# A change to a kernel

A Trainium2 kernel in raw Bass. Each change is traced through the code before it is run; then its result is given, and at the end why.

## The inputs

The reference program's inputs, by name, type and shape:

~~~text
r_dense_x: float32 [512, 128]
ids: int32 [512, 26]
tbl_0: float32 [1250, 128]
tbl_1: float32 [12500, 128]
tbl_2: float32 [1250, 128]
tbl_3: float32 [1000, 128]
tbl_4: float32 [1250, 128]
tbl_5: float32 [1250, 128]
tbl_6: float32 [125000, 128]
tbl_7: float32 [12500, 128]
tbl_8: float32 [1250, 128]
tbl_9: float32 [1000, 128]
tbl_10: float32 [1000, 128]
tbl_11: float32 [1250, 128]
tbl_12: float32 [1000, 128]
tbl_13: float32 [12500, 128]
tbl_14: float32 [12500, 128]
tbl_15: float32 [12500, 128]
tbl_16: float32 [12500, 128]
tbl_17: float32 [1250, 128]
tbl_18: float32 [12500, 128]
tbl_19: float32 [12500, 128]
tbl_20: float32 [1250, 128]
tbl_21: float32 [1250, 128]
tbl_22: float32 [1000, 128]
tbl_23: float32 [1250, 128]
tbl_24: float32 [1250, 128]
tbl_25: float32 [1000, 128]
W_top1: float32 [479, 512]
b_top1: float32 [512]
W_top2: float32 [512, 256]
b_top2: float32 [256]
W_top3: float32 [256, 1]
~~~

## The kernel

This version passes the check below.

~~~python
from contextlib import ExitStack
import concourse.bass as bass
from concourse import mybir
F32 = mybir.dt.float32
F32R = mybir.dt.float32r
I32 = mybir.dt.int32
ALU = mybir.AluOpType
ACT = mybir.ActivationFunctionType
P = 128
TILES = 4
BATCH = TILES * P
FIELDS = 26
SLOTS = FIELDS + 1
D = 128
VOCAB = [1250, 12500, 1250, 1000, 1250, 1250, 125000, 12500, 1250, 1000, 1000, 1250, 1000,
         12500, 12500, 12500, 12500, 1250, 12500, 12500, 1250, 1250, 1000, 1250, 1250, 1000]
EARLY_FIELDS = [3, 9, 10, 12, 22]
LATE_FIELDS = [25, 0, 2, 4]
ONEHOT_FIELDS = EARLY_FIELDS + LATE_FIELDS
GATHER_FIELDS = [f for f in range(FIELDS) if f not in ONEHOT_FIELDS]
SLOT_FIELDS = EARLY_FIELDS + [FIELDS] + LATE_FIELDS + GATHER_FIELDS
NE = len(EARLY_FIELDS)
NL = len(LATE_FIELDS)
NO = len(ONEHOT_FIELDS)
NG = len(GATHER_FIELDS)
DENSE = NE
KNOWN = NO + 1
ROWS = 125
CHUNKS = [VOCAB[f] // ROWS for f in ONEHOT_FIELDS]
CHUNK0 = [sum(CHUNKS[:i]) for i in range(NO)]
MAX_CHUNKS = max(CHUNKS)
HELD = 4
MADE = 3
GROUP_SIZES = [4, 4, 4, 3, 2]
GROUPS = [range(sum(GROUP_SIZES[:i]), sum(GROUP_SIZES[:i + 1])) for i in range(len(GROUP_SIZES))]
NGROUPS = len(GROUPS)
HALF_GROUPS = [range(2), range(2, NGROUPS)]
HALVES = [slice(0, GROUPS[1].stop), slice(GROUPS[1].stop, NG)]
JQ = P // 4
QB = JQ // 2
H1 = 512
H2 = 256
N1 = H1 // P
N2 = H2 // P
PACKS = [
    (1, 0, [(2, 2, 13)]),
    (2, 0, [(4, 4, 6), (1, 0, 2), (0, 1, 2)]),
    (26, 24, [(0, 1, 2)]),
    (4, 0, [(8, 8, 3), (1, 0, 4), (0, 1, 4)]),
    (8, 0, [(1, 0, 8), (0, 1, 8)]),
    (24, 16, [(1, 0, 3), (0, 1, 8)]),
    (16, 0, [(1, 0, 11), (0, 1, 16)]),
]
def pack_order():
    order = []
    for g0, f0, dims in PACKS:
        box = [(f0, g0)]
        for step_g, step_f, count in dims:
            box = [(f + n * step_f, g + n * step_g) for f, g in box for n in range(count)]
        order += box
    return order
PAIRS = SLOTS * (SLOTS - 1) // 2
assert sorted(pack_order()) == [(f, g) for f in range(SLOTS) for g in range(f + 1, SLOTS)]
PAIR_CHUNKS = -(-PAIRS // P)
LATE_AFTER = {"gram": [NE], "pairs": [NE + 1], "layer1": [NE + 2, NE + 3]}
MAKE_BEFORE = {"dots": [NE, NE + 1], "pairs_t": [NE + 2], "h1": [NE + 3]}
TURN_AFTER = {1: ["late"], 2: [0, 1], 3: [2], 4: [3, 4]}
WX_AFTER, W1_AFTER, W2_AFTER = HELD, NE + 1, NE + 3
RELOAD_AFTER = {NE + 1: 0, NE + 2: 1}
START_GROUPS = [3, 4]
NEXT_AFTER = {"gram": [0], "pairs": [1], "layer1": [2]}
def slot(i):
    return i if i < NE else i + 1
def build(nc, ids_gather, ids_late_in, ids_onehot, x, tables, w1, b1, w2, b2, w3, out):
    with ExitStack() as ctx:
        def sb(name, shape, dt=F32):
            return ctx.enter_context(nc.sbuf_tensor(name, shape, dt))
        def sem(name):
            return ctx.enter_context(nc.semaphore(name))
        ident = sb("ident", [P, P])
        zeros = sb("zeros", [P, P])
        row_ids = sb("row_ids", [P, 2, MAX_CHUNKS])
        ids_now = sb("ids_now", [P, NG], I32)
        ids_late = sb("ids_late", [P, NL], I32)
        ids_wide = sb("ids_wide", [P, HELD, BATCH], I32)
        table = sb("table", [P, HELD, MAX_CHUNKS, D])
        high = sb("high", [P, HELD, MAX_CHUNKS, D], F32R)
        low = sb("low", [P, MADE, MAX_CHUNKS, D], F32R)
        onehot = sb("onehot", [P, MADE, MAX_CHUNKS, BATCH], F32R)
        rows = sb("rows", [P, NG, D])
        rows_late = sb("rows_late", [P, NL, D])
        x_rows = sb("x_rows", [P, TILES, D])
        known = sb("known", [P, KNOWN, BATCH])
        vecs = sb("vecs", [P, P, SLOTS])
        dots = sb("dots", [P, SLOTS, 32])
        pairs = sb("pairs", [P, PAIR_CHUNKS * P])
        pairs_t = sb("pairs_t", [P, PAIR_CHUNKS, P])
        w1_sb = sb("w1_sb", [P, PAIR_CHUNKS + 1, H1])
        w2_sb = sb("w2_sb", [P, N1, H2])
        w3_sb = sb("w3_sb", [P, N2])
        b1_sb = sb("b1_sb", [P, N1])
        b2_sb = sb("b2_sb", [P, N2])
        h1 = sb("h1", [P, N1, P])
        h2 = sb("h2", [P, N2, P])
        y = sb("y", [1, BATCH])
        turn_ps = ctx.enter_context(nc.psum_tensor("turn_ps", [P, 2, 512], F32))
        look_ps = ctx.enter_context(nc.psum_tensor("look_ps", [P, 2, 512], F32))
        gram_ps = ctx.enter_context(nc.psum_tensor("gram_ps", [P, 2, 512], F32))
        mlp_ps = ctx.enter_context(nc.psum_tensor("mlp_ps", [P, 2, 512], F32))
        ids_landed = [sem("ids_landed_a"), sem("ids_landed_b")]
        ids_late_landed = sem("ids_late_landed")
        wide_landed = [sem(f"wide_landed{i}") for i in range(NO)]
        x_landed = sem("x_landed")
        table_landed = [sem(f"table_landed{i}") for i in range(NO)]
        wx_landed, w1_landed, w2_landed, small_landed = sem("wx_landed"), sem("w1_landed"), sem("w2_landed"), sem("small_landed")
        rows_landed = [sem(f"rows_landed{g}") for g in range(NGROUPS)]
        rows_late_landed = sem("rows_late_landed")
        group_begun = sem("group_begun")
        blank = sem("blank")
        consts_ready = sem("consts_ready")
        zeros_ready = sem("zeros_ready")
        high_ready = sem("high_ready")
        low_ready = sem("low_ready")
        onehot_ready = sem("onehot_ready")
        turned = sem("turned")
        turn_saved = sem("turn_saved")
        looked = sem("looked")
        look_saved = sem("look_saved")
        known_placed = sem("known_placed")
        gram_done = sem("gram_done")
        dots_ready = sem("dots_ready")
        pairs_packed = sem("pairs_packed")
        pairs_turned = sem("pairs_turned")
        pairs_saved = [sem("pairs_saved_dve"), sem("pairs_saved_act")]
        h1_done = sem("h1_done")
        h1_saved = [sem("h1_saved_dve"), sem("h1_saved_act")]
        h2_done = sem("h2_done")
        h2_saved = [sem("h2_saved_dve"), sem("h2_saved_act")]
        y_done = sem("y_done")
        y_saved = sem("y_saved")
        out_landed = sem("out_landed")
        ids_tiles = ids_gather.rearrange("(t p) f -> t p f", p=P)
        h_cols = [slice(n * P, (n + 1) * P) for n in range(4)]
        def samples(i):
            return slice(0 if i < NE else P, BATCH)
        def table_of(i):
            return table[0:ROWS, i % HELD, 0:CHUNKS[i], :]
        def high_of(i):
            return high[0:ROWS, i % HELD, 0:CHUNKS[i], :]
        def low_of(i):
            return low[0:ROWS, i % MADE, 0:CHUNKS[i], :]
        def table_dma(eng, i):
            eng.dma_start(table_of(i), tables[ONEHOT_FIELDS[i]].rearrange("(p k) d -> p k d", p=ROWS)
                          ).then_inc(table_landed[i], 16)
        def wide_dma(eng, i):
            eng.dma_start(ids_wide[:, i % HELD, :],
                          ids_onehot[i * BATCH:(i + 1) * BATCH].rearrange("(o n) -> o n", o=1)
                          .to_broadcast([P, BATCH])).then_inc(wide_landed[i], 16)
        block = ctx.enter_context(nc.Block())
        @block.sync
        def _(sp):
            def reload_ids(t, h):
                for g in HALF_GROUPS[h]:
                    sp.wait_ge(rows_landed[g], t * (16 * len(GROUPS[g])) + 16 * len(GROUPS[g]))
                sp.dma_start(ids_now[:, HALVES[h]], ids_tiles[t + 1, :, HALVES[h]]).then_inc(ids_landed[h], 16)
            sp.dma_start(ids_late[:], ids_late_in).then_inc(ids_late_landed, 16)
            table_dma(sp, 0)
            for h in range(2):
                sp.dma_start(ids_now[:, HALVES[h]], ids_tiles[0, :, HALVES[h]]).then_inc(ids_landed[h], 16)
            for i in range(1, HELD):
                wide_dma(sp, i)
                table_dma(sp, i)
            sp.dma_start(b1_sb[:], b1).then_inc(small_landed, 16)
            sp.dma_start(b2_sb[:], b2).then_inc(small_landed, 16)
            sp.dma_start(w3_sb[:], w3).then_inc(small_landed, 16)
            for i in range(HELD, NO):
                sp.wait_ge(onehot_ready, CHUNK0[i - HELD + 1])
                wide_dma(sp, i)
                sp.wait_ge(low_ready, i - HELD + 1)
                table_dma(sp, i)
                if i in RELOAD_AFTER:
                    reload_ids(0, RELOAD_AFTER[i])
                if i == WX_AFTER:
                    sp.dma_start(w1_sb[:, PAIR_CHUNKS, :], w1[:, PAIR_CHUNKS * H1:]).then_inc(wx_landed, 16)
                if i == W1_AFTER:
                    sp.dma_start(w1_sb[:, 0:PAIR_CHUNKS, :].rearrange("p c n -> p (c n)"), w1[:, 0:PAIR_CHUNKS * H1]
                                 ).then_inc(w1_landed, 16)
                if i == W2_AFTER:
                    sp.dma_start(w2_sb[:], w2.rearrange("(n p) m -> p n m", p=P)).then_inc(w2_landed, 16)
            with sp.Fori(1, TILES - 1) as t:
                for h in range(2):
                    reload_ids(t, h)
            sp.wait_ge(y_saved, TILES)
            sp.dma_start(out.rearrange("b o -> o b"), y[:]).then_inc(out_landed, 16)
            sp.wait_ge(out_landed, 16)
        @block.gpsimd
        def _(pool):
            nc.gpsimd.memset(ident[:], 0.0).then_inc(blank, 1)
            pool.wait_ge(blank, 1)
            nc.gpsimd.affine_select(out=ident[:], in_=ident[:], compare_op=ALU.not_equal, fill=1.0, base=0,
                                    pattern=[[-1, P]], channel_multiplier=1).then_inc(consts_ready, 1)
            for i, n in enumerate((8, 10)):
                nc.gpsimd.iota(row_ids[:, i, 0:n], pattern=[[1, n]], base=0, channel_multiplier=n,
                               allow_small_or_imprecise_dtypes=True).then_inc(consts_ready, 1)
            def gather_tile(t, first):
                for h in range(2):
                    pool.wait_ge(ids_landed[h], t * 16 + 16)
                    for g in HALF_GROUPS[h]:
                        if not first:
                            pool.wait_ge(turned, t * NGROUPS + (g + 3 - NGROUPS))
                            pool.sem_inc(group_begun, 1)
                        for i in GROUPS[g]:
                            nc.gpsimd.indirect_dma_start(
                                rows[:, i, :], None, tables[GATHER_FIELDS[i]],
                                bass.IndirectOffsetOnAxis(ap=ids_now[:, i:i + 1], axis=0)
                            ).then_inc(rows_landed[g], 16)
            pool.wait_ge(ids_late_landed, 16)
            for i in range(NL):
                nc.gpsimd.indirect_dma_start(
                    rows_late[:, i, :], None, tables[LATE_FIELDS[i]],
                    bass.IndirectOffsetOnAxis(ap=ids_late[:, i:i + 1], axis=0)).then_inc(rows_late_landed, 16)
            gather_tile(0, True)
            with pool.Fori(1, TILES) as t:
                gather_tile(t, False)
        @block.tensor
        def _(pe):
            def look_up(i):
                if i >= 2:
                    pe.wait_ge(look_saved, i - 1)
                pe.wait_ge(high_ready, i + 1)
                products = [(part[:, k, :], k) for part in (high_of(i), low_of(i)) for k in range(CHUNKS[i])]
                for n, (rows_of_table, k) in enumerate(products):
                    if n < CHUNKS[i]:
                        pe.wait_ge(onehot_ready, CHUNK0[i] + k + 1)
                    elif n == CHUNKS[i]:
                        pe.wait_ge(low_ready, i + 1)
                    mm = nc.tensor.matmul(look_ps[:, i % 2, samples(i)], rows_of_table,
                                          onehot[0:ROWS, i % MADE, k, samples(i)],
                                          start=(n == 0), stop=(n == len(products) - 1))
                mm.then_inc(looked, 1)
            def turn_group(t, u):
                pe.wait_ge(turn_saved, t * NGROUPS + (u + 1))
                pe.wait_ge(rows_landed[u], t * (16 * len(GROUPS[u])) + 16 * len(GROUPS[u]))
                for n, i in enumerate(GROUPS[u]):
                    mm = nc.tensor.transpose(turn_ps[:, u % 2, n * P:(n + 1) * P], rows[:, i, :], ident[:])
                mm.then_inc(turned, 1)
            pe.wait_ge(zeros_ready, 1)
            for b in range(2):
                for q in range(0, QB, 4):
                    nc.tensor.matmul(gram_ps[:, b, q * SLOTS:(q + 4) * SLOTS], zeros[:], zeros[:, 0:4 * SLOTS],
                                     start=True, stop=True)
            pe.wait_ge(consts_ready, 3)
            pe.wait_ge(x_landed, 16)
            for i in range(TILES):
                mm = nc.tensor.transpose(turn_ps[:, 0, i * P:(i + 1) * P], x_rows[:, i, :], ident[:])
            mm.then_inc(turned, 1)
            for i in range(NE):
                look_up(i)
                for u in TURN_AFTER.get(i, []):
                    if u == "late":
                        pe.wait_ge(rows_late_landed, 16 * NL)
                        for n in range(NL):
                            mm = nc.tensor.transpose(turn_ps[:, 1, n * P:(n + 1) * P], rows_late[:, n, :], ident[:])
                        mm.then_inc(turned, 1)
                    else:
                        turn_group(0, u)
            def between(t, step, first, last):
                if not last:
                    for u in NEXT_AFTER[step]:
                        turn_group(t + 1, u)
                if first:
                    for i in LATE_AFTER.get(step, []):
                        look_up(i)
            def layer2(done):
                for b in range(2):
                    pe.wait_ge(h1_saved[b], done)
                for m in range(N2):
                    for n in range(N1):
                        mm = nc.tensor.matmul(look_ps[:, m, 0:P], w2_sb[:, n, m * P:(m + 1) * P],
                                              h1[:, n, :], start=(n == 0), stop=(n == N1 - 1))
                mm.then_inc(h2_done, 1)
            def layer3(done):
                for b in range(2):
                    pe.wait_ge(h2_saved[b], done)
                for m in range(N2):
                    mm = nc.tensor.matmul(look_ps[0:1, 1, P:2 * P], w3_sb[:, m:m + 1], h2[:, m, :],
                                          start=(m == 0), stop=(m == N2 - 1))
                mm.then_inc(y_done, 1)
            def tile(t, first, last):
                if not first:
                    for u in START_GROUPS:
                        turn_group(t, u)
                if not first:
                    for b in range(2):
                        pe.wait_ge(h1_saved[b], t)
                for n in range(N1):
                    nc.tensor.matmul(mlp_ps[:, n // 2, h_cols[n % 2]], w1_sb[:, PAIR_CHUNKS, n * P:(n + 1) * P],
                                     known[:, DENSE, bass.ts(t, P)], start=(n % 2 == 0), stop=False,
                                     skip_group_check=True)
                pe.wait_ge(known_placed, t + 1)
                pe.wait_ge(turn_saved, t * NGROUPS + NGROUPS + 2)
                for b in range(2):
                    for q in range(QB):
                        for j in range(4):
                            v = vecs[:, j * JQ + b * QB + q, :]
                            mm = nc.tensor.matmul(gram_ps[32 * j:32 * j + SLOTS, b, q * SLOTS:(q + 1) * SLOTS],
                                                  v, v, start=True, stop=True)
                mm.then_inc(gram_done, 1)
                if not first:
                    layer2(t)
                between(t, "gram", first, last)
                pe.wait_ge(pairs_packed, t + 1)
                for c in range(PAIR_CHUNKS):
                    mm = nc.tensor.transpose(gram_ps[:, c // 2, (c % 2) * P:(c % 2 + 1) * P],
                                             pairs[:, c * P:(c + 1) * P], ident[:])
                mm.then_inc(pairs_turned, 1)
                between(t, "pairs", first, last)
                if not first:
                    layer3(t)
                if first:
                    pe.wait_ge(w1_landed, 16)
                for b in range(2):
                    pe.wait_ge(pairs_saved[b], t + 1)
                for n in range(N1):
                    for c in range(PAIR_CHUNKS):
                        mm = nc.tensor.matmul(mlp_ps[:, n // 2, h_cols[n % 2]], w1_sb[:, c, n * P:(n + 1) * P],
                                              pairs_t[:, c, :], start=False, stop=(c == PAIR_CHUNKS - 1),
                                              skip_group_check=True)
                mm.then_inc(h1_done, 1)
                between(t, "layer1", first, last)
            pe.wait_ge(wx_landed, 16)
            tile(0, True, False)
            pe.wait_ge(look_saved, NO)
            pe.wait_ge(w2_landed, 16)
            pe.wait_ge(small_landed, 48)
            with pe.Fori(1, TILES - 1) as t:
                tile(t, False, False)
            tile(TILES - 1, False, True)
            layer2(TILES)
            layer3(TILES)
        @block.vector
        def _(dve):
            copy = nc.vector.tensor_copy
            def make_look_up(i):
                dve.wait_ge(wide_landed[i], 16)
                if i >= MADE:
                    dve.wait_ge(looked, i - MADE + 1)
                for k in range(CHUNKS[i]):
                    nc.vector.tensor_scalar(onehot[:, i % MADE, k, samples(i)], ids_wide[:, i % HELD, samples(i)],
                                            row_ids[:, (CHUNKS[i] - 8) // 2, k:k + 1], None, ALU.is_equal
                                            ).then_inc(onehot_ready, 1)
                dve.wait_ge(high_ready, i + 1)
                nc.vector.tensor_tensor(low_of(i), table_of(i), high_of(i).bitcast(F32), ALU.subtract
                                        ).then_inc(low_ready, 1)
            def late_look_ups(step):
                for i in MAKE_BEFORE.get(step, []):
                    make_look_up(i)
            nc.vector.memset(zeros[:], 0.0).then_inc(zeros_ready, 1)
            nc.vector.memset(pairs[:, PAIRS:], 0.0)
            dve.wait_ge(consts_ready, 3)
            for i in range(NE):
                make_look_up(i)
            def save_h2(done):
                dve.wait_ge(h2_done, done)
                nc.vector.tensor_scalar(h2[:, 0, :], look_ps[:, 0, 0:P], b2_sb[:, 0:1], 0.0, ALU.add,
                                        ALU.max).then_inc(h2_saved[0], 1)
            def tile(t, first, last):
                if first:
                    late_look_ups("dots")
                dve.wait_ge(gram_done, t + 1)
                nc.vector.transpose(dots[:], gram_ps[:, :, 0:QB * SLOTS].rearrange("p h (q g) -> p g h q", g=SLOTS)
                                    ).then_inc(dots_ready, 1)
                dve.wait_ge(dots_ready, t + 1)
                at = 0
                for g, f, dims in PACKS:
                    n = 1
                    for _, _, count in dims:
                        n *= count
                    src = bass.AP(tensor=dots[:].tensor, offset=g * 32 + f,
                                  ap=[[SLOTS * 32, P]] + [[32 * step_g + step_f, count]
                                                          for step_g, step_f, count in dims])
                    names = "abc"[:len(dims)]
                    dst = pairs[:, at:at + n]
                    if len(dims) > 1:
                        dst = dst.rearrange(f"p ({' '.join(names)}) -> p {' '.join(names)}",
                                            **{x: d[2] for x, d in zip(names, dims)})
                    ins = copy(dst, src)
                    at += n
                ins.then_inc(pairs_packed, 1)
                if first:
                    late_look_ups("pairs_t")
                else:
                    save_h2(t)
                dve.wait_ge(pairs_turned, t + 1)
                copy(pairs_t[:, 0:2, :], gram_ps[:, 0, 0:2 * P].rearrange("p (c b) -> p c b", c=2)
                     ).then_inc(pairs_saved[0], 1)
                if first:
                    late_look_ups("h1")
                dve.wait_ge(h1_done, t + 1)
                for n in range(2):
                    ins = nc.vector.tensor_scalar(h1[:, n, :], mlp_ps[:, 0, h_cols[n]], b1_sb[:, n:n + 1],
                                                  0.0, ALU.add, ALU.max)
                ins.then_inc(h1_saved[0], 1)
            dve.wait_ge(small_landed, 48)
            tile(0, True, False)
            with dve.Fori(1, TILES - 1) as t:
                tile(t, False, False)
            tile(TILES - 1, False, True)
            save_h2(TILES)
        @block.scalar
        def _(act):
            copy = nc.scalar.copy
            wide_dma(act, 0)
            act.dma_start(x_rows[:], x.rearrange("(t p) d -> p t d", p=P)).then_inc(x_landed, 16)
            def spread(bank, n):
                return bank[:, 0:n * P].rearrange("p (s b) -> p b s", b=P)
            def make_high(i):
                act.wait_ge(table_landed[i], 16)
                if i >= HELD:
                    act.wait_ge(looked, i - HELD + 1)
                copy(high_of(i), table_of(i)).then_inc(high_ready, 1)
            def save_look_up(i):
                act.wait_ge(looked, i + 1)
                copy(known[:, slot(i), samples(i)], look_ps[:, i % 2, samples(i)]).then_inc(look_saved, 1)
            def place(t, slots):
                return copy(vecs[:, :, slots], known[:, slots, bass.ts(t, P)].rearrange("p s b -> p b s"))
            def save_group(t, u):
                act.wait_ge(turned, t * NGROUPS + (u + 3))
                copy(vecs[:, :, KNOWN + GROUPS[u].start:KNOWN + GROUPS[u].stop],
                     spread(turn_ps[:, u % 2, :], len(GROUPS[u]))).then_inc(turn_saved, 1)
            make_high(0)
            act.wait_ge(turned, 1)
            copy(known[:, DENSE, :], turn_ps[:, 0, :]).then_inc(turn_saved, 1)
            make_high(1)
            for i in range(NE):
                make_high(i + 2)
                if i == NE - 1:
                    act.wait_ge(look_saved, NE - 1)
                    place(0, slice(0, NE - 1))
                save_look_up(i)
                for u in TURN_AFTER.get(i, []):
                    if u == "late":
                        act.wait_ge(turned, 2)
                        copy(vecs[:, :, NE + 1:KNOWN], spread(turn_ps[:, 1, :], NL)).then_inc(turn_saved, 1)
                    else:
                        save_group(0, u)
            act.wait_ge(turn_saved, 1)
            act.wait_ge(look_saved, NE)
            place(0, slice(NE - 1, NE + 1)).then_inc(known_placed, 1)
            def between(t, step, first, last):
                if not last:
                    for u in NEXT_AFTER[step]:
                        save_group(t + 1, u)
                if first:
                    for i in LATE_AFTER.get(step, []):
                        save_look_up(i)
            def save_h2(done):
                act.wait_ge(h2_done, done)
                nc.scalar.activation(h2[:, 1, :], look_ps[:, 1, 0:P], ACT.Relu,
                                     bias=b2_sb[:, 1:2]).then_inc(h2_saved[1], 1)
            def save_y(t, done):
                act.wait_ge(y_done, done)
                copy(y[:, bass.ts(t, P)], look_ps[0:1, 1, P:2 * P]).then_inc(y_saved, 1)
            def tile(t, first, last):
                if first:
                    for i in range(NE + 2, NO):
                        make_high(i)
                if not first:
                    for u in START_GROUPS:
                        save_group(t, u)
                if not last:
                    act.wait_ge(gram_done, t + 1)
                    if not first:
                        place(t + 1, slice(0, KNOWN)).then_inc(known_placed, 1)
                if not first:
                    save_h2(t)
                between(t, "gram", first, last)
                act.wait_ge(pairs_turned, t + 1)
                copy(pairs_t[:, 2, :], gram_ps[:, 1, 0:P]).then_inc(pairs_saved[1], 1)
                between(t, "pairs", first, last)
                if not first:
                    save_y(t - 1, t)
                act.wait_ge(h1_done, t + 1)
                for n in range(2, N1):
                    ins = nc.scalar.activation(h1[:, n, :], mlp_ps[:, 1, h_cols[n - 2]], ACT.Relu,
                                               bias=b1_sb[:, n:n + 1])
                ins.then_inc(h1_saved[1], 1)
                between(t, "layer1", first, last)
                if first:
                    act.wait_ge(look_saved, NO)
                    place(t + 1, slice(0, KNOWN)).then_inc(known_placed, 1)
            act.wait_ge(small_landed, 48)
            tile(0, True, False)
            with act.Fori(1, TILES - 1) as t:
                tile(t, False, False)
            tile(TILES - 1, False, True)
            save_h2(TILES)
            save_y(TILES - 1, TILES)
def kernel(**inputs):
    import numpy as np
    import concourse.bacc as bacc
    from concourse.bass_utils import run_bass_kernel_spmd
    row_of = {}
    for i in range(SLOTS):
        for j in range(i + 1, SLOTS):
            row_of[i, j] = len(row_of)
    order = [row_of[tuple(sorted((SLOT_FIELDS[f], SLOT_FIELDS[g])))] for f, g in pack_order()]
    w1_in = np.asarray(inputs["W_top1"])
    w1 = np.zeros(((PAIR_CHUNKS + 1) * P, H1), w1_in.dtype)
    w1[:PAIRS] = w1_in[np.array(order)]
    w1[PAIR_CHUNKS * P:] = w1_in[PAIRS:]
    ids = np.asarray(inputs["ids"])
    arrays = {
        "ids_gather": ids[:, GATHER_FIELDS],
        "ids_late": ids[:P, LATE_FIELDS],
        "ids_onehot": ids[:, ONEHOT_FIELDS].T.reshape(-1),
        "x": inputs["r_dense_x"],
        "w1": w1.reshape(PAIR_CHUNKS + 1, P, H1).transpose(1, 0, 2).reshape(P, -1),
        "b1": np.asarray(inputs["b_top1"]).reshape(N1, P).T,
        "w2": inputs["W_top2"],
        "b2": np.asarray(inputs["b_top2"]).reshape(N2, P).T,
        "w3": np.asarray(inputs["W_top3"]).reshape(N2, P).T,
    }
    for f in range(FIELDS):
        arrays[f"tbl_{f}"] = inputs[f"tbl_{f}"]
    nc = bacc.Bacc("TRN2", target_bir_lowering=False, num_devices=1)
    given, dram = {}, {}
    for name, a in arrays.items():
        given[f"{name}_dram"] = np.ascontiguousarray(a)
        dram[name] = nc.dram_tensor(f"{name}_dram", given[f"{name}_dram"].shape,
                                    mybir.dt.from_np(given[f"{name}_dram"].dtype), kind="ExternalInput").ap()
    out = nc.dram_tensor("out_dram", (BATCH, 1), F32, kind="ExternalOutput").ap()
    build(nc, dram["ids_gather"], dram["ids_late"], dram["ids_onehot"], dram["x"], [dram[f"tbl_{f}"] for f in range(FIELDS)],
          dram["w1"], dram["b1"], dram["w2"], dram["b2"], dram["w3"], out)
    result = run_bass_kernel_spmd(nc, [given], core_ids=[0])
    return result.results[0]["out_dram"]
~~~

## The check

Each version is built for the chip and then run in the instruction-level simulator with its race detector on. The run must end, and the outputs must be finite and agree with the reference within bounds. A version can fail by a data race, a semaphore race, a deadlock, NaN or inf, wrong values, a read of memory that it has not written, or a refusal by the build. The simulator fills memory that was never written with NaN and refuses most reads of bytes that still belong to an earlier tile.

## Change 1, to the kernel above

~~~diff
--- before.py
+++ after.py
@@ -42,6 +42,7 @@
 H2 = 256
 N1 = H1 // P
 N2 = H2 // P
+N1_ORDER = [0, 2, 1, 3]
 PACKS = [
     (1, 0, [(2, 2, 13)]),
     (2, 0, [(4, 4, 6), (1, 0, 2), (0, 1, 2)]),
@@ -68,6 +69,7 @@
 WX_AFTER, W1_AFTER, W2_AFTER = HELD, NE + 1, NE + 3
 RELOAD_AFTER = {NE + 1: 0, NE + 2: 1}
 START_GROUPS = [3, 4]
+KEEP_CLOCK = 11
 NEXT_AFTER = {"gram": [0], "pairs": [1], "layer1": [2]}
 def slot(i):
     return i if i < NE else i + 1
@@ -272,27 +274,29 @@
                     for i in LATE_AFTER.get(step, []):
                         look_up(i)
             def layer2(done):
-                for b in range(2):
-                    pe.wait_ge(h1_saved[b], done)
                 for m in range(N2):
-                    for n in range(N1):
+                    for at, n in enumerate(N1_ORDER):
+                        if m == 0:
+                            pe.wait_ge(h1_saved[n // 2], done * 2 + (n % 2 - 1))
                         mm = nc.tensor.matmul(look_ps[:, m, 0:P], w2_sb[:, n, m * P:(m + 1) * P],
-                                              h1[:, n, :], start=(n == 0), stop=(n == N1 - 1))
-                mm.then_inc(h2_done, 1)
+                                              h1[:, n, :], start=(at == 0), stop=(at == N1 - 1))
+                    mm.then_inc(h2_done, 1)
             def layer3(done):
-                for b in range(2):
-                    pe.wait_ge(h2_saved[b], done)
                 for m in range(N2):
+                    pe.wait_ge(h2_saved[m], done)
                     mm = nc.tensor.matmul(look_ps[0:1, 1, P:2 * P], w3_sb[:, m:m + 1], h2[:, m, :],
                                           start=(m == 0), stop=(m == N2 - 1))
                 mm.then_inc(y_done, 1)
             def tile(t, first, last):
                 if not first:
                     for u in START_GROUPS:
+                        if last and u == START_GROUPS[-1]:
+                            for _ in range(KEEP_CLOCK):
+                                nc.tensor.matmul(look_ps[:, 0, 2 * P:3 * P], zeros[:], zeros[:], start=True, stop=True)
                         turn_group(t, u)
                 if not first:
                     for b in range(2):
-                        pe.wait_ge(h1_saved[b], t)
+                        pe.wait_ge(h1_saved[b], t * 2)
                 for n in range(N1):
                     nc.tensor.matmul(mlp_ps[:, n // 2, h_cols[n % 2]], w1_sb[:, PAIR_CHUNKS, n * P:(n + 1) * P],
                                      known[:, DENSE, bass.ts(t, P)], start=(n % 2 == 0), stop=False,
@@ -313,20 +317,21 @@
                 for c in range(PAIR_CHUNKS):
                     mm = nc.tensor.transpose(gram_ps[:, c // 2, (c % 2) * P:(c % 2 + 1) * P],
                                              pairs[:, c * P:(c + 1) * P], ident[:])
-                mm.then_inc(pairs_turned, 1)
+                    if c in (1, PAIR_CHUNKS - 1):
+                        mm.then_inc(pairs_turned, 1)
                 between(t, "pairs", first, last)
                 if not first:
                     layer3(t)
                 if first:
                     pe.wait_ge(w1_landed, 16)
-                for b in range(2):
-                    pe.wait_ge(pairs_saved[b], t + 1)
-                for n in range(N1):
+                for n in N1_ORDER:
                     for c in range(PAIR_CHUNKS):
+                        if n == N1_ORDER[0] and c % 2 == 0:
+                            pe.wait_ge(pairs_saved[c // 2], t + 1)
                         mm = nc.tensor.matmul(mlp_ps[:, n // 2, h_cols[n % 2]], w1_sb[:, c, n * P:(n + 1) * P],
                                               pairs_t[:, c, :], start=False, stop=(c == PAIR_CHUNKS - 1),
                                               skip_group_check=True)
-                mm.then_inc(h1_done, 1)
+                    mm.then_inc(h1_done, 1)
                 between(t, "layer1", first, last)
             pe.wait_ge(wx_landed, 16)
             tile(0, True, False)
@@ -361,7 +366,7 @@
             for i in range(NE):
                 make_look_up(i)
             def save_h2(done):
-                dve.wait_ge(h2_done, done)
+                dve.wait_ge(h2_done, done * 2 - 1)
                 nc.vector.tensor_scalar(h2[:, 0, :], look_ps[:, 0, 0:P], b2_sb[:, 0:1], 0.0, ALU.add,
                                         ALU.max).then_inc(h2_saved[0], 1)
             def tile(t, first, last):
@@ -391,16 +396,15 @@
                     late_look_ups("pairs_t")
                 else:
                     save_h2(t)
-                dve.wait_ge(pairs_turned, t + 1)
+                dve.wait_ge(pairs_turned, t * 2 + 1)
                 copy(pairs_t[:, 0:2, :], gram_ps[:, 0, 0:2 * P].rearrange("p (c b) -> p c b", c=2)
                      ).then_inc(pairs_saved[0], 1)
                 if first:
                     late_look_ups("h1")
-                dve.wait_ge(h1_done, t + 1)
                 for n in range(2):
-                    ins = nc.vector.tensor_scalar(h1[:, n, :], mlp_ps[:, 0, h_cols[n]], b1_sb[:, n:n + 1],
-                                                  0.0, ALU.add, ALU.max)
-                ins.then_inc(h1_saved[0], 1)
+                    dve.wait_ge(h1_done, t * N1 + (N1_ORDER.index(n) + 1))
+                    nc.vector.tensor_scalar(h1[:, n, :], mlp_ps[:, 0, h_cols[n]], b1_sb[:, n:n + 1],
+                                            0.0, ALU.add, ALU.max).then_inc(h1_saved[0], 1)
             dve.wait_ge(small_landed, 48)
             tile(0, True, False)
             with dve.Fori(1, TILES - 1) as t:
@@ -455,7 +459,7 @@
                     for i in LATE_AFTER.get(step, []):
                         save_look_up(i)
             def save_h2(done):
-                act.wait_ge(h2_done, done)
+                act.wait_ge(h2_done, done * 2)
                 nc.scalar.activation(h2[:, 1, :], look_ps[:, 1, 0:P], ACT.Relu,
                                      bias=b2_sb[:, 1:2]).then_inc(h2_saved[1], 1)
             def save_y(t, done):
@@ -475,16 +479,15 @@
                 if not first:
                     save_h2(t)
                 between(t, "gram", first, last)
-                act.wait_ge(pairs_turned, t + 1)
+                act.wait_ge(pairs_turned, t * 2 + 2)
                 copy(pairs_t[:, 2, :], gram_ps[:, 1, 0:P]).then_inc(pairs_saved[1], 1)
                 between(t, "pairs", first, last)
                 if not first:
                     save_y(t - 1, t)
-                act.wait_ge(h1_done, t + 1)
                 for n in range(2, N1):
-                    ins = nc.scalar.activation(h1[:, n, :], mlp_ps[:, 1, h_cols[n - 2]], ACT.Relu,
-                                               bias=b1_sb[:, n:n + 1])
-                ins.then_inc(h1_saved[1], 1)
+                    act.wait_ge(h1_done, t * N1 + (N1_ORDER.index(n) + 1))
+                    nc.scalar.activation(h1[:, n, :], mlp_ps[:, 1, h_cols[n - 2]], ACT.Relu,
+                                         bias=b1_sb[:, n:n + 1]).then_inc(h1_saved[1], 1)
                 between(t, "layer1", first, last)
                 if first:
                     act.wait_ge(look_saved, NO)
~~~

### Trace

1. Hunks in order.
- `N1_ORDER = [0, 2, 1, 3]` is a new order of the four layer-1 column blocks. `KEEP_CLOCK = 11` is a count.
- `layer2`: waits on `h1_saved` per block, a new accumulation order, and `h2_done` incremented twice per call (look_ps banks 0 and 1).
- `layer3`: the wait on `h2_saved[m]` moves inside the m loop (look_ps bank 1, row 0, columns P:2P).
- `tile` on PE: 11 matmuls of zeros into look_ps bank 0, columns 2P:3P, in the last tile. The `h1_saved` wait becomes `t * 2`.
- Pair transposes: `pairs_turned` is incremented after c=1 and c=2 (gram_ps banks 0 and 1).
- Layer 1: order 0, 2, 1, 3 with `pairs_saved` waits inside, and `h1_done` incremented four times per tile (mlp_ps banks 0 and 1).
- DVE and ACT: thresholds on `h2_done`, `pairs_turned` and `h1_done` rescaled, and `h1_saved` incremented per block.

2. Do the rescaled counts agree? PAIRS = 27*26/2 = 351, so PAIR_CHUNKS = 3. `pairs_turned` rises at c=1 and c=2, two per tile. DVE waits for t*2+1 (1, 3, 5, 7) and ACT for t*2+2 (2, 4, 6, 8). `h1_done` rises by four per tile. DVE n=0 waits for t*4+1 and n=1 for t*4+3; ACT n=2 waits for t*4+2 and n=3 for t*4+4. In tile 0 those are 1, 3, 2, 4, and in tile 3 they are 13, 15, 14, 16. Each matches the block's position in `N1_ORDER`.

3. `h1_saved[b]` gains two per tile. `layer2(1)` waits for 1 (n=0), 1 (n=2), 2 (n=1), 2 (n=3). `layer2(4)` waits for 7, 7, 8, 8. The tile-start wait `t * 2` is 2 at t=1 and 6 at t=3. `h2_done`: DVE waits for done*2-1 (1..7) and ACT for done*2 (2..8). One engine increments each semaphore in its own order, so no wait can be met by different increments. Nothing starves either: every awaited increment precedes its wait in the chain of a tile.

4. Could layer 1 read pairs_t before it is written? In the first block, `if n == N1_ORDER[0] and c % 2 == 0` waits on `pairs_saved[0]` before c=0 and on `pairs_saved[1]` before c=2. Chunks 0 and 1 come from DVE and chunk 2 from ACT. The remaining blocks follow on PE. This place holds.

5. Pair transposes: c=0 and c=1 fill gram_ps bank 0, and c=2 fills bank 1. DVE released at c=1 reads `gram_ps[:, 0, 0:2 * P]`, bank 0, while PE writes bank 1. Different banks, so the earlier release is clean.

6. Accumulation in `layer2`: `start=(at == 0)` falls on n=0 and `stop` on n=3, so each m sums the same four blocks. In layer 1 the dense matmuls still open both banks with `start=(n % 2 == 0)`, and the pair matmuls use start=False. Reordering blocks changes no sum. WAR on h1: a tile's h1 writes wait for that tile's `h1_done`, which follows `layer2(t)` on PE, and the TensorE page has matmuls completing in program order.

7. The clock matmuls: zeros is written by the memset awaited through `zeros_ready`, and the operands are 128 by 128 in SBUF with output in one bank. At t=3 the last DVE read of look_ps bank 0 was `save_h2(2)`. Its `h2_saved[0]` was awaited by `layer3(2)` in tile 2. The written columns are never read afterwards, and `first_mm` there clears bits of finished groups only. No fault.

8. mlp_ps under early release: is a bank shared between PE and a reader? At `h1_done` = t*4+1 DVE reads `mlp_ps[:, 0, h_cols[0]]` in bank 0. PE goes on to n=2 (bank 1, three matmuls), then n=1, which writes bank 0 columns P:2P. No wait on `h1_saved[0]` stands between n=2 and n=1. The bytes differ but the bank and all four quadrants are the same. Likewise ACT reads n=2 in bank 1 while PE may reach n=3 in bank 1. Three intervening matmuls probably separate them in time, yet no semaphore does. The Trainium skill's PSUM page says to guard by bank and quadrant, not by address, and that disjoint columns still collide. The old code waited for all four blocks first. This is an unordered bank conflict, possible on some schedules.

9. `layer3` with the split wait. The old code waited for both `h2_saved[0]` and `h2_saved[1]` before any matmul. Now m=0 waits only for `h2_saved[0]` and then writes `look_ps[0:1, 1, P:2 * P]`, bank 1, quadrant 0. ACT's `save_h2` reads `look_ps[:, 1, 0:P]`, bank 1, all quadrants. Does anything else order them? The final calls: `layer2(4)` finishes m=0 (`h2_done` = 7) and DVE starts on bank 0 while PE runs four m=1 matmuls in bank 1. `h2_done` = 8 releases ACT to read bank 1. PE next needs `h2_saved[0]` >= 4, which DVE has probably reached during the m=1 matmuls. PE then issues the m=0 matmul into bank 1 just as ACT reads bank 1. No line waits on `h2_saved[1]` before that write.

10. The same question within the loop: between `layer2(t)` and `layer3(t)` PE passes `turn_group(t + 1, 0)`, `pairs_packed` and `turn_group(t + 1, 1)`. The last waits for `turn_saved` >= (t+1)*5+2, reached by group 4 of tile t, which ACT saves before `save_h2(t)`. The other waits are on DVE or DMA. So no order there either, though the distance is longer. The final call is the tight one, with the overlap close to certain.

11. h2 data itself: m=1 waits `h2_saved[1]` before reading h2[:, 1, :], and m=0 waits `h2_saved[0]`. Next-tile writes of h2 wait for later `h2_done` increments, after `layer3` on PE. `save_y` reads bank 1 after `y_done`, and the next bank-1 write in `layer2` comes after ACT's later `h1_saved[1]` increments. These stay ordered.

12. Weighing. Counts, values and byte-level dependences all hold, so wrong values, hang and semaphore race are unlikely. The remaining faults are bank sharing: mlp_ps banks 0 and 1 (met first, in tile 0, as an unordered pair), and look_ps bank 1 between `layer3` m=0 and ACT's `save_h2`, which also overlaps in time at the tail. The forecast is a data race by PSUM bank conflict. A pass remains possible if the race detector compares only bytes.

Verdict before the run: it fails with a data race (chance of passing: 32 in 100).

### Result

The version failed with a data race.

~~~text
PsumBankConflict: PSUM bank conflict (core 0): DVE READ(mlp_ps) and the earlier PE WRITE(mlp_ps) both use PSUM bank 6, partitions 0-31, and nothing orders them: the earlier instruction is PE instruction #301 and engine DVE is only synchronized with PE instructions through #295.
Prior Instruction I-697 :  PE Matmult out=[dt.float32@mlp_ps_set+128:[[1024, 128], [1, 128]]] in=[dt.float32@pairs_t_set+256:[[384, 128], [1, 128]], dt.float32@w1_sb_set+1152:[[2048, 128], [1, 128]]] start_tensor_calc=False stop_tensor_calc=True tile_size=(128, 128) tile_position=(0, 0)  update:S[h1_done]++1
Current Instruction I-1358 : DVE TensorScalarPtr wait:S[h1_done]>=1 out=[dt.float32@h1_set:[[512, 128], [1, 128]]] in=[dt.float32@mlp_ps_set:[[1024, 128], [1, 128]], dt.float32@b1_sb_set:[[4, 128], [1, 1]], 0] op0=AluOpType.add reverse0=False op1=AluOpType.max reverse1=False apply_transpose=False is_tensor_scalar_addr=False is_scalar_tensor_tensor=False is_tensor_tensor_scan=False negate_second_output=False  update:S[h1_saved_dve]++1
~~~

## Trying a fix

Step 8 found this. DVE, released by `h1_done` >= 1 after PE #295, reads block 0 in bank 6, `mlp_ps` bank 0; PE #301 is block 1's chunk 2 there (`mlp_ps_set+128`, `w1_sb_set+1152`). ACT's block 2 wait and step 9's `layer3` write share the slip.

~~~diff
--- before.py
+++ after.py
@@ -283,6 +283,7 @@
                     mm.then_inc(h2_done, 1)
             def layer3(done):
+                for b in range(N2):
+                    pe.wait_ge(h2_saved[b], done)
                 for m in range(N2):
-                    pe.wait_ge(h2_saved[m], done)
                     mm = nc.tensor.matmul(look_ps[0:1, 1, P:2 * P], w3_sb[:, m:m + 1], h2[:, m, :],
                                           start=(m == 0), stop=(m == N2 - 1))
@@ -403,5 +404,5 @@
                     late_look_ups("h1")
                 for n in range(2):
-                    dve.wait_ge(h1_done, t * N1 + (N1_ORDER.index(n) + 1))
+                    dve.wait_ge(h1_done, t * N1 + (N1_ORDER.index(n | 1) + 1))
                     nc.vector.tensor_scalar(h1[:, n, :], mlp_ps[:, 0, h_cols[n]], b1_sb[:, n:n + 1],
                                             0.0, ALU.add, ALU.max).then_inc(h1_saved[0], 1)
@@ -486,5 +487,5 @@
                     save_y(t - 1, t)
                 for n in range(2, N1):
-                    act.wait_ge(h1_done, t * N1 + (N1_ORDER.index(n) + 1))
+                    act.wait_ge(h1_done, t * N1 + (N1_ORDER.index(n | 1) + 1))
                     nc.scalar.activation(h1[:, n, :], mlp_ps[:, 1, h_cols[n - 2]], ACT.Relu,
                                          bias=b1_sb[:, n:n + 1]).then_inc(h1_saved[1], 1)
~~~

`n | 1` names the later block of each bank, so DVE waits for t*4+3 and ACT for t*4+4; PE then writes only bank 1 while DVE reads bank 0. `layer3` writes after both `h2_saved` counts, so ACT's read of `look_ps` bank 1 is over. All awaited increments still precede their waits, and the early bank 0 release stays. The remaining risk is a hidden conflict around the clock matmuls or `layer2`. Chance of passing: 90 in 100.

The patched version passed the check.

The pass confirms that the three edits together satisfy the check; no run tested the `layer3` hunk or ACT's wait alone, and the patched version was not run on a chip. It cures the reported fault by ordering each h1 read of `mlp_ps` after PE's layer-1 writes of that tile to that bank. It gives up the release of blocks 0 and 2 before their bank mates and the split `h2_saved` wait, while DVE still starts before block 3 ends.

## Why change 1 failed

The rule goes by bank and quadrant, not by bytes, in the message and on the Trainium skill's PSUM page. Before the change, one `h1_done` signal after all four blocks meant that no matmul of that tile's layer 1 followed. By that page a chip would be harmed whenever the accesses overlap in time (not run): PSUM_COLLISION, and mostly wrong data for the reader.

The trace in hindsight. The forecast was right. Step 8 decided it: "No wait on `h1_saved[0]` stands between n=2 and n=1" names the very pair reported. One detail is false: step 10's "The other waits are on DVE or DMA" overlooks that `turn_group(t + 1, 0)` also waits on ACT, for `turn_saved` >= (t+1)*5+1. Group 3 of tile t reaches that count, and ACT saves it before `save_h2(t)`, so the conclusion of step 10 stands.

The result settles step 12's doubt that the detector "compares only bytes": it objects to disjoint columns. The timing remarks in steps 8 to 10 ("probably", "close to certain") are guesses, not run.

The second fault of steps 9 and 10, `layer3` m=0 writing look_ps bank 1 beside ACT's `save_h2`, is not reported by any run. It follows from the code alone. The patched version lacks it, because `layer3` awaits both `h2_saved` counts before its first matmul.

To carry over. When one completion signal is split into several so that a reader of PSUM starts sooner, list every matmul the PE issues after each early signal and before a wait that orders it, directly or through another engine, after that reader, and check that none writes the reader's bank in the same quadrants, even at other columns.
